# A change to a kernel

A Trainium2 kernel in raw Bass. Each change is traced through the code before it is run; then its result is given, and at the end why.

## The inputs

The reference program's inputs, by name, type and shape:

~~~text
L0_attn_x: float32 [2, 512, 256]
L0_attn_Wq: float32 [256, 256]
L0_attn_bq: float32 [256]
L0_attn_Wk: float32 [256, 256]
L0_attn_bk: float32 [256]
L0_attn_Wv: float32 [256, 256]
L0_attn_bv: float32 [256]
L0_ffn_gate_w: float32 [64, 256]
L0_ffn_w_gate_up: float32 [64, 352, 256]
L0_ffn_w_down: float32 [64, 256, 176]
L0_ffn_ws_gate_up: float32 [704, 256]
L0_ffn_ws_down: float32 [256, 352]
~~~

## The kernel

This version passes the check below. Parts that the changes do not touch are left out, as marked.

~~~python
from contextlib import ExitStack
import concourse.bass as bass
from concourse import mybir
P = 128
T, H = 1024, 256
NC = T // P
E, TOPK, F = 64, 6, 176
FS = 352
HEADS, D = 8, 32
HG = P // D
NG = H // P
SEQ_CHUNKS = 4
D16 = E // 2
ROW = H + E + D16
EXTRA = 1
TILES = E + EXTRA
RING = 16
TILE_BITS = 7
F1 = P
F2 = F - F1
W1C = 2 * 2 * F + H
Y_BUFS = 30
SCATTER_LAG = 3
SCATTER_SKIPPED = (1, 4, 7)
KS_SLOT = 2
BIG = 3.0e38
UNCHOSEN = 4096.0
SKIP = 8192
PAIRS = NC // 2
C32 = {}
_at = 0
for _n, _w in (("ident", P), ("dest_first", 1), ("mask8", 8), ("iota_e", E), ("iota_s", P), ("gc", NG), ("kscale", HEADS), ("qscale", NG * P), ("decay", HEADS * P)):
    C32[_n] = (_at, _at + _w)
    _at += _w
# ... lines 35 to 37 left out
AHEAD = 8
FIRST_LOADS = 12
WARM_UP = 14
PACE = 3
LOOP_PACE = 2
# ... lines 43 to 48 left out
def build(nc, x, wq, wkv, bq, bkv, gate, sgu, sdn, w1, w2, c32, c16, out):
    f32, f16, i32, i16 = mybir.dt.float32, mybir.dt.float16, mybir.dt.int32, mybir.dt.int16
    ALU = mybir.AluOpType
    ACT = mybir.ActivationFunctionType
    AX = mybir.AxisListType.X
    table = nc.dram_tensor("table", [T, ROW], f32, kind="Internal").ap()
    parts = nc.dram_tensor("parts", [T * TOPK, H], f32, kind="Internal").ap()
    with ExitStack() as ctx:
        def sb(name, shape, dt=f32):
            return ctx.enter_context(nc.sbuf_tensor(name, shape, dt))
        def sem(name):
            return ctx.enter_context(nc.semaphore(name))
        k32 = sb("k32", [P, C32W])
        k16 = sb("k16", [P, C16W], f16)
        def c_32(n):
            return k32[:, C32[n][0]:C32[n][1]]
        def c_16(n):
            return k16[:, C16[n][0]:C16[n][1]]
        ident = c_32("ident")
        def slab(name, words):
            return sb(name, [P, words])
        def view(s, at, *dims, dt=f32):
            n = 1
            for d in dims:
                n *= d
            v = s[:, at:at + n * mybir.dt.size(dt) // 4]
            if dt != f32:
                v = v.bitcast(dt)
            names = "abcd"[:len(dims)]
            return v.rearrange(f"p ({' '.join(names)}) -> p {' '.join(names)}", **dict(zip(names, dims)))
        tab_slab = slab("tab_slab", NC * ROW)
        tab = view(tab_slab, 0, NC, ROW)
        tab16 = view(tab_slab, 0, NC, 2 * ROW, dt=i16)
        x_again = view(tab_slab, 0, NC, H)
        x_slab = slab("x_slab", NC * H)
        x_sb = view(x_slab, 0, NC, H)
        qT = view(x_slab, 0, NG, T)
        xnT = sb("xnT", [P, NG, T])
        stats = sb("stats", [P, NC, 6])
        mv = sb("mv", [P, NC, 2])
        rs = sb("rs", [P, 4, NC])
        gate_sb = sb("gate_sb", [P, NG, E])
        early_w = slab("early_w", 3 * NG * H)
        wq_sb = view(early_w, 0, NG, H)
        wkv_sb = view(early_w, NG * H, NG, 2 * H)
        bq_sb = sb("bq_sb", [P, NG])
        bkv_sb = sb("bkv_sb", [P, 2 * H])
        sdn_sb = sb("sdn_sb", [P, 3, H])
        LG = NC * (E + 2)
        NE = NC * E
        route = slab("route", 2 * LG + 2 * NE)
        lg = view(route, 0, NC, E + 2)
        lgm = view(route, LG, NC, E + 2)
        ex = view(route, 2 * LG, NC, E)
        exm = view(route, 2 * LG + NE, NC, E)
        rank_i = sb("rank_i", [P, NE], i32)
        digits = slab("digits", AHEAD * ROW)
        lo_i = view(digits, 0, NE, dt=i32)
        hi_i = view(digits, NE, NE, dt=i32)
        lo_h = view(digits, 2 * NE, NE, dt=f16)
        hi_h = view(digits, 2 * NE + NE // 2, NE, dt=f16)
        ov_sel = view(route, NE, NC, E)
        dest = view(route, 0, NE)
        ov_hot = view(route, 2 * NE, NC, P, dt=f16)
        state = view(route, 0, SEQ_CHUNKS - 1, NG, P)
        st_new = view(route, (SEQ_CHUNKS - 1) * NG * P, SEQ_CHUNKS - 2, NG, P)
        rank_f = sb("rank_f", [P, NE])
        top8 = sb("top8", [P, NC, 8])
# ... lines 117 to 140 left out
        with nc.sbuf_tensor("w1_ring", [P, RING * W1C], f32) as ring:
            w1_sb = view(ring, 0, RING, W1C)
        with nc.sbuf_tensor("first_slots", [P, FIRST_LOADS * W1C], f32), \
                nc.sbuf_tensor("xn_hi", [P, NG, T], f32) as xn_hi, nc.sbuf_tensor("xn_lo0", [P, T], f32) as xn_lo0:
# ... lines 145 to 148 left out
        sdn_hi = sb("sdn_hi", [P, 3, H])
        pT = sb("pT", [P, 4, HG * P])
        end_of_ring = slab("end_of_ring", RING * W1C - 2 * NG * T - 6 * T - 3 * H - 4 * HG * P)
        with nc.sbuf_tensor("first_w2_slots", [P, FIRST_LOADS * H], f32), \
                nc.sbuf_tensor("wkv_lo", [P, NG, 2 * H], f32) as wkv_lo:
            pass
        w2_slab = slab("w2_slab", RING * H)
        w2_sb = view(w2_slab, 0, RING, H)
        ks = view(w2_slab, KS_SLOT * H, NC, H)
        stmp = view(w2_slab, (KS_SLOT + NC) * H, 2, 512)
        o_slots = (0, 1, KS_SLOT + NC + 4, KS_SLOT + NC + 5, *range(KS_SLOT + NC, KS_SLOT + NC + 4))
        o_parts = [w2_slab[:, n * H:(n + 1) * H] for n in o_slots]
        gcol = sb("gcol", [P, AHEAD], i32)
        rows = view(digits, 0, AHEAD, ROW)
        rows16 = view(digits, 0, AHEAD, 2 * ROW, dt=i16)
        xT_both = sb("xT_both", [P, 4, H])
        xT, xT_lo = xT_both[:, 0:2, :], xT_both[:, 2:4, :]
        wkv_hi = xT_both.rearrange("p (k a) h -> p k (a h)", k=NG)
        sdn_lo = xT_both[:, 0:3, :]
        sg = sb("sg", [P, 2, F])
        act_slab = slab("act_slab", 8 * P)
        act = view(act_slab, 0, 2, 2 * P)
        aT = view(act_slab, 4 * P, 2, 2 * P)
        total = view(act_slab, 0, 2, H)
        with nc.sbuf_tensor("xn_lo1", [P, T], f32) as xn_lo1:
            xn_lo = (xn_lo0, xn_lo1)
        product_slab = slab("product_slab", 4 * H)
        sprod = view(product_slab, 0, 2, 2 * H)
        kv = sb("kv", [P, NC, 2 * H])
        with nc.sbuf_tensor("one_hots", [P, 24 * NE // 2], f32) as hots:
            lo_hot = view(hots, 0, NC * 8, 16, 8, dt=f16)
            hi_hot = view(hots, 16 * NE // 2, 8, NC, E, dt=f16)
        w_split = slab("w_split", 6 * 4 * F)
        w_hi = view(w_split, 0, 4, 4 * F)
        w_lo = view(w_split, 4 * 4 * F, 2, 4 * F)
        part_sb = [view(slab_, at, 2, TOPK // 2, H)
                   for slab_, at in ((early_w, 0), (w_split, 0), (w_split, TOPK * H), (digits, 0))]
        sgu_sb = sb("sgu_sb", [P, NG, 2 * FS])
        end_of_hots = slab("end_of_hots", 3 * H)
        def blocks(s, first, count):
            return [s[:, first + n * H:first + (n + 1) * H] for n in range(count)]
        y_bufs = blocks(early_w, 0, 5) + blocks(product_slab, 0, 4) + blocks(route, 0, 2)
        y_bufs += blocks(route, 6 * H, 2) + blocks(early_w, 5 * H, 1) + blocks(route, 2 * H, 2)
        y_bufs += blocks(tab_slab, 0, NC * ROW // H) + blocks(end_of_hots, 0, 3)
        assert len(y_bufs) == Y_BUFS
        Y_PRODUCTS, Y_STATES, Y_SELECT = range(5, 9), (9, 10, 14, 15), (14, 15)
        banks = ctx.enter_context(nc.psum_tensor("ps", [P, 8, 512], f32))
        ps = [banks[:, b, :] for b in range(8)]
        pair_in = [sem(f"pair_in{q}") for q in range(PAIRS)]
        ident_in = sem("ident_in")
        c16_in = sem("c16_in")
        c32_in = sem("c32_in")
# ... lines 201 to 222 left out
        kv_ps, kv_sb = sem("kv_ps"), sem("kv_sb")
# ... lines 224 to 230 left out
        y_out = [sem(f"y_out{b}") for b in range(Y_BUFS)]
        dest_ready = sem("dest_ready")
        scol_ready, ov_dest_ready = sem("scol_ready"), sem("ov_dest_ready")
        parts_added = [sem(f"parts_added{q}") for q in range(PAIRS)]
        w2_zero = sem("w2_zero")
        ov_hot_ready, ov_list_ps, ov_idx_ready, ov_expert_ready = (
            sem("ov_hot_ready"), sem("ov_list_ps"), sem("ov_idx_ready"), sem("ov_expert_ready"))
        ov_rows_in, ov_w_in = sem("ov_rows_in"), sem("ov_w_in")
        x_again_in = sem("x_again_in")
        sgu_ps, stmp_sb = sem("sgu_ps"), sem("stmp_sb")
        kvb_ready, qs_ready, ks_ready = sem("kvb_ready"), sem("qs_ready"), sem("ks_ready")
        prod_sb, shi_sb, slo_sb = sem("prod_sb"), sem("shi_sb"), sem("slo_sb")
        sdn_hi_ready, sdn_lo_ready = sem("sdn_hi_ready"), sem("sdn_lo_ready")
        kT_ps, kT_sb = sem("kT_ps"), sem("kT_sb")
        s_ps, p_sb = sem("s_ps"), sem("p_sb")
        o_ps, st_ps, st_sb = sem("o_ps"), sem("st_ps"), sem("st_sb")
        total_ready, x_sum, res_sb, last_sb = sem("total_ready"), sem("x_sum"), sem("res_sb"), sem("last_sb")
        o_sb, state_zero = sem("o_sb"), sem("state_zero")
        st_sum = sem("st_sum")
        out_done = sem("out_done")
        waited = sem("waited")
        x_v = x.rearrange("(c p) h -> p c h", p=P)
        out_v = out.rearrange("(c p) h -> p c h", p=P)
        parts_v = parts.rearrange("(p c k) h -> p c k h", c=NC, k=TOPK)
        table_v = table.rearrange("(c p) h -> p c h", p=P)
        def rr(ap):
            return ap.bitcast(mybir.dt.float32r)
        def bc(ap, shape):
            return ap.unsqueeze(2).to_broadcast(shape)
        ov_steps = sem("ov_steps")
        LO_POOL = 3
        LISTED = (4,)
        def y_stores(b):
            return 16 * len(range(b, TILES, Y_BUFS))
        block = ctx.enter_context(nc.Block())
        @block.sync
        def _(sp):
            for n in range(4):
                sp.dma_start(x_sb[:, 2 * n:2 * n + 2, :], x_v[:, 2 * n:2 * n + 2, :]).then_inc(pair_in[n], 16)
            sp.dma_start(k32[:, 0:C32_FIRST], c32[:, 0:C32_FIRST]).then_inc(ident_in, 16)
            sp.dma_start(gate_sb[:], gate).then_inc(gate_in, 16)
            sp.dma_start(wq_sb[:], wq).then_inc(wq_in, 16)
# ... lines 273 to 277 left out
            def load_expert(slot, e):
                sp.dma_start(w1_sb[:, slot, :], w1[e, :, :]).then_inc(w_in[slot], 16)
                sp.dma_start(w2_sb[0:F2, slot, :], w2[e, :, :]).then_inc(w_in[slot], 16)
# ... lines 281 to 288 left out
            def slot_free(t):
                sp.wait_ge(y_ps, t + 1)
                sp.sem_inc(waited, 1)
            with sp.Fori(0, E // RING - 1) as i:
                for s in range(RING):
                    slot_free(i * RING + s)
                    sp.wait_ge(w_in[(s - LOOP_PACE) % RING], i * 32 + (64 if s >= LOOP_PACE else 32))
                    e = i * RING + (RING + s)
                    sp.dma_start(w1_sb[:, s, :], w1[bass.ds(e, 1), :, :].rearrange("a p c -> p (a c)"))\
# ... lines 298 to 330 left out
                        .then_inc(ov_w_in, 16)
            sp.wait_ge(y_ps, n_ov + TILES)
            sp.sem_inc(waited, 1)
            sp.wait_ge(y_out[0], n_ov * 16 + y_stores(0))
            sp.sem_inc(waited, 1)
            for b in range(1, Y_BUFS):
                sp.wait_ge(y_out[b], y_stores(b))
            for q in range(PAIRS):
                sp.dma_start(part_sb[q], parts_v[:, 2 * q:2 * q + 2, 0:TOPK // 2, :]).then_inc(pair_in[q], 16)
            for n in range(2):
                sp.dma_start(x_again[:, 4 * n:4 * n + 4, :], x_v[:, 4 * n:4 * n + 4, :]).then_inc(x_again_in, 16)
            for c in range(NC):
                if c < NC - 1:
                    sp.wait_ge(res_sb, c + 1)
                else:
                    sp.wait_ge(last_sb, 1)
                sp.dma_start(out_v[:, c, :], x_again[:, c, :]).then_inc(out_done, 16)
            sp.wait_ge(out_done, 16 * NC)
        @block.gpsimd
        def _(pool):
            nc.gpsimd.memset(zero[:], 0.0).then_inc(zero_ready, 1)
            nc.gpsimd.memset(silu_try[:], 0.0).then_inc(zero_ready, 1)
            nc.gpsimd.memset(w2_slab[:, 0:FIRST_LOADS * H], 0.0).then_inc(w2_zero, 1)
            nc.gpsimd.memset(act[:], 0.0).then_inc(zero_ready, 1)
            pool.wait_ge(xn_ready, NC)
            pool.dma_start(table_v[:, :, 0:H], tab[:, :, 0:H]).then_inc(table_out, 16)
            G = nc.gpsimd
# ... lines 358 to 373 left out
            pool.wait_ge(columns_ready, 2)
            pool.dma_start(table_v[:, :, H:ROW], tab[:, :, H:ROW]).then_inc(table_out, 16)
            pool.wait_ge(hot_ready, 2)
            nc.gpsimd.memset(rows[:], 0.0).then_inc(zero_ready, 1)
            pool.wait_ge(zero_ready, 4)
            pool.wait_ge(table_out, 32)
            def gather(r):
                pool.indirect_dma_start(
                    out=rows[:, r, :], out_offset=None, in_=table,
                    in_offset=bass.IndirectOffsetOnAxis(ap=gcol[:, r:r + 1], axis=0),
                    bounds_check=T - 1, oob_is_err=False).then_inc(rows_in[r], 16)
            pool.wait_ge(gcol_ready, 1)
            for r in range(AHEAD):
                gather(r)
            def fetch(t, k):
                pool.wait_ge(gcol_ready, t + 2)
                gather(k % AHEAD)
            def scatter(t):
                pool.wait_ge(scol_ready, t + 1)
                pool.wait_ge(y_sb, t + 1)
                pool.indirect_dma_start(
                    out=parts, out_offset=bass.IndirectOffsetOnAxis(ap=scol[:, t:t + 1], axis=0),
                    in_=y_bufs[t % Y_BUFS], in_offset=None, bounds_check=T * TOPK - 1,
                    oob_is_err=False).then_inc(y_out[t % Y_BUFS], 16)
            scattered = 0
            for t in range(TILES - AHEAD):
# ... lines 400 to 407 left out
            with pool.If(n_ov > 0):
                with pool.Fori(0, n_ov) as j:
                    pool.wait_ge(ov_idx_ready, j + 1)
                    pool.sem_inc(waited, 1)
                    pool.indirect_dma_start(
                        out=rows[:, 0, :], out_offset=None, in_=table,
                        in_offset=bass.IndirectOffsetOnAxis(ap=ov_idx[:, 0:1], axis=0),
                        bounds_check=T - 1, oob_is_err=False).then_inc(ov_rows_in, 16)
                    pool.wait_ge(y_sb, j + (TILES + 1))
                    pool.wait_ge(ov_dest_ready, j + 1)
                    pool.sem_inc(waited, 1)
                    pool.indirect_dma_start(
                        out=parts, out_offset=bass.IndirectOffsetOnAxis(ap=ov_idx[:, 1:2], axis=0),
                        in_=y_bufs[0], in_offset=None, bounds_check=T * TOPK - 1,
                        oob_is_err=False).then_inc(y_out[0], 16)
            for q in range(PAIRS):
                pool.wait_ge(pair_in[q], 32)
                pool.dma_start(part_sb[q], parts_v[:, 2 * q:2 * q + 2, TOPK // 2:TOPK, :], accum_op=ALU.add)\
                    .then_inc(parts_added[q], 16)
            for c in range(NC - 1):
                pool.wait_ge(o_sb, c + 1)
                pool.wait_ge(x_sum, c // 2 + 1)
                G.tensor_tensor(x_again[:, c, :], o_parts[c], x_again[:, c, :], ALU.add).then_inc(res_sb, 1)
        @block.scalar
        def _(act_e):
            act_e.wait_ge(var_ready, 1)
# ... lines 434 to 464 left out
            def split_w(i, k):
                t = i * RING + k
                act_e.wait_ge(w_in[k % RING], i * 32 + 32 * (k // RING + 1))
                if not (isinstance(t, int) and t < 4):
                    act_e.wait_ge(gu_ps, t - 3)
                nc.scalar.copy(rr(w_hi[:, k % 4, :]), w1_sb[:, k % RING, 0:4 * F]).then_inc(whi_sb, 1)
            def evac_xT(t, k):
                act_e.wait_ge(xT_ps, t + 1)
                if not (isinstance(t, int) and t < 2):
                    act_e.wait_ge(gu_ps, t - 1)
                nc.scalar.copy(rr(xT[:, k % 2, :]), ps[k % 2][:, 0:H]).then_inc(xT_sb, 1)
            def silu(t, k):
                act_e.wait_ge(gu_ps, t + 1)
                if not (isinstance(t, int) and t < 2):
                    act_e.wait_ge(act_sb, t - 1)
                nc.scalar.activation(sg[:, k % 2, :], ps[2 + k % 2][:, 0:F], ACT.Silu).then_inc(sg_sb, 1)
            def evac_aT(t, k):
                act_e.wait_ge(aT_ps, t + 1)
                if not (isinstance(t, int) and t < 2):
                    act_e.wait_ge(y_ps, t - 1)
                nc.scalar.copy(aT[:, k % 2, :], ps[4 + k % 2][:, 0:2 * P]).then_inc(aT_sb, 1)
            def evac_y(t):
                act_e.wait_ge(y_ps, t + 1)
                if t >= Y_BUFS:
                    act_e.wait_ge(y_out[t % Y_BUFS], 16 * (t // Y_BUFS))
                nc.scalar.copy(y_bufs[t % Y_BUFS], ps[6 + t % 2][:, 0:H]).then_inc(y_sb, 1)
            for c in range(NC):
                act_e.wait_ge(kv_ps, c + 1)
# ... lines 493 to 501 left out
            def expert_act(i, k, ahead=3):
                t = i * RING + k
                if not (isinstance(t, int) and t < 2):
                    evac_y(t - 2)
                if ahead >= 3:
                    split_w(i, k + 3)
                if ahead >= 1:
                    silu(t + 1, k + 1)
                if ahead >= 2:
                    evac_xT(t + 2, k)
                evac_aT(t, k)
# ... lines 513 to 518 left out
            with act_e.If(n_ov > 0):
                with act_e.Fori(0, n_ov) as j:
# ... lines 521 to 529 left out
                    act_e.wait_ge(y_out[0], j * 16 + y_stores(0))
                    nc.scalar.copy(y_bufs[0], ps[6][:, 0:H]).then_inc(y_sb, 1)
            act_e.wait_ge(y_ps, n_ov + TILES)
            act_e.wait_ge(kvb_ready, NC)
            act_e.wait_ge(shared_in, 96)
            def scale_k(h, chunks):
                nc.scalar.activation(ks[:, chunks, h * D:(h + 1) * D], kv[:, chunks, h * D:(h + 1) * D], ACT.Identity,
                                     scale=c_32("kscale")[:, h:h + 1]).then_inc(ks_ready, 1)
# ... lines 538 to 540 left out
            def high_product(n):
                rows_n = P if n % 3 < 2 else last
                act_e.wait_ge(prod_sb, n + 1)
                nc.scalar.copy(rr(sact_hi[0:rows_n, n % 3, (n // 3) * 512:(n // 3 + 1) * 512]),
                               sprod[0:rows_n, n % 2, :]).then_inc(shi_sb, 1)
            for n in range(6):
                act_e.wait_ge(sgu_ps, n + 1)
# ... lines 548 to 563 left out
            def evac_state(c, g):
                m = c % SEQ_CHUNKS
                act_e.wait_ge(st_ps, NG * (c - c // SEQ_CHUNKS) + g + 1)
                if c >= SEQ_CHUNKS:
                    act_e.wait_ge(st_sum, NG * max(m, 1))
                    if m == 0:
                        act_e.wait_ge(o_ps, 2 * 2)
                for h in range(HG):
                    rows_h, cols_h = slice(h * D, (h + 1) * D), slice(h * D, (h + 1) * D)
                    dst = state[rows_h, 0, g, cols_h] if m == 0 else st_new[rows_h, m - 1, g, cols_h]
                    ins = nc.scalar.copy(dst, ps[6 + g][rows_h, cols_h])
                ins.then_inc(st_sb, 1)
            def evac_o(c):
                act_e.wait_ge(o_ps, 2 * (c + 1))
                nc.scalar.copy(o_parts[c], ps[4 + c % 2][:, 0:H]).then_inc(o_sb, 1)
            act_e.wait_ge(state_zero, 2)
            act_e.wait_ge(prod_sb, 6)
# ... lines 581 to 588 left out
        def _(dve):
            step = [0]
            def link(ins):
                step[0] += 1
                ins.then_inc(dve_step, 1)
                dve.wait_ge(dve_step, step[0])
            V = nc.vector
            for c in range(NC):
                if c % 2 == 0:
                    dve.wait_ge(pair_in[c // 2], 16)
                ins = V.bn_stats(stats[:, c, :], x_sb[:, c, :])
            link(ins)
            for c in range(NC):
                ins = V.bn_aggr(mv[:, c, :], stats[:, c, :])
            link(ins)
            V.tensor_scalar(rs[:, 0, :], mv[:, :, 1], 1e-5, None, ALU.add).then_inc(var_ready, 1)
            dve.wait_ge(std_ready, 1)
            link(V.reciprocal(rs[:, 2, :], rs[:, 1, :]))
            link(V.tensor_tensor(rs[:, 3, :], rs[:, 2, :], rs[:, 2, :], ALU.mult))
            link(V.scalar_tensor_tensor(rs[:, 3, :], rs[:, 3, :], -0.5, rs[:, 0, :], ALU.mult, ALU.mult))
            link(V.scalar_tensor_tensor(rs[:, 2, :], rs[:, 3, :], 1.5, rs[:, 2, :], ALU.add, ALU.mult))
# ... lines 610 to 624 left out
            link(V.tensor_scalar(neg_max[:], top8[:, :, 0], -1.0, None, ALU.mult))
            V.memset(top8[:, :, TOPK:8], BIG).then_inc(shifted_ready, 1)
            dve.wait_ge(shifted_ready, 1)
            for c in range(NC):
# ... lines 629 to 634 left out
            flat = chosen[:].rearrange("p c e -> p (c e)")
            V.tensor_tensor_scan(dest, flat, flat, c_32("dest_first"), ALU.add, ALU.max).then_inc(dest_ready, 1)
            dve.wait_ge(rank_ps, 1)
            link(V.scalar_tensor_tensor(rank_i[:], chosen[:].rearrange("p c e -> p (c e)"), -UNCHOSEN, ps[5][:],
# ... lines 639 to 663 left out
            def indices(lst, tmp, g_out):
                link(V.tensor_scalar(tmp, lst, 0.0, float(SKIP + 1), ALU.is_equal, ALU.mult))
                return V.scalar_tensor_tensor(g_out, lst, -1.0, tmp, ALU.add, ALU.add)
            link(indices(ps[4][:, 0:E], pad[:, 0:E], gidx[:, 0:E]))
            V.tensor_copy(gcol[:], gidx[:, 0:AHEAD]).then_inc(gcol_ready, 1)
            V.tensor_copy(rank_f[:], rank_i[:])
            dve.wait_ge(rank_ps, 2)
# ... lines 671 to 673 left out
            link(V.tensor_tensor_scan(ov[:, 1, :], ov_ones[:], ov[:, 0, :], 0.0, ALU.mult, ALU.add))
            V.tensor_scalar(ov_n[:], ov[0:1, 1, E - 1:E], float(-EXTRA), 0.0, ALU.add, ALU.max).then_inc(ov_ready, 1)
            V.tensor_tensor(ov[:, 2, :], ov[:, 1, :], ov[:, 0, :], ALU.subtract).then_inc(counts_read, 1)
            dve.wait_ge(counts_read, 1)
            def gate_up(t, k, comb):
                dve.wait_ge(sg_sb, t + 1)
                if not (isinstance(t, int) and t < 2):
                    dve.wait_ge(aT_ps, t - 1)
                V.scalar_tensor_tensor(act[:, k % 2, 0:F], ps[2 + k % 2][:, F:2 * F], comb, sg[:, k % 2, :],
                                       ALU.mult, ALU.mult).then_inc(act_sb, 1)
            def w_low(t, k):
                dve.wait_ge(whi_sb, t + 1)
                if not (isinstance(t, int) and t < 2):
                    dve.wait_ge(gu_ps, t - 1)
                V.tensor_tensor(rr(w_lo[:, k % 2, :]), w1_sb[:, k % RING, 0:4 * F], w_hi[:, k % 4, :],
                                ALU.subtract).then_inc(wlo_sb, 1)
            def x_low(t, k):
                dve.wait_ge(xT_sb, t + 1)
                V.tensor_tensor(rr(xT_lo[:, k % 2, :]), ps[k % 2][:, 0:H], xT[:, k % 2, :], ALU.subtract)\
                    .then_inc(xlo_sb, 1)
            def extra_expert(n, chained):
                chained(V.tensor_scalar(ov_one[:, n, :], ov[:, 1, :], ov_j[:], None, ALU.is_gt))
                chained(V.scalar_tensor_tensor(ov_one[:, n, :], ov[:, 2, :], ov_j[:], ov_one[:, n, :],
                                               ALU.is_le, ALU.mult))
                chained(V.tensor_tensor(ov[:, 3, :], ov_one[:, n, :], c_32("iota_e"), ALU.mult))
                chained(V.tensor_reduce(ov_s[:, 0:1], ov[:, 3, :], AX, ALU.add))
                V.tensor_copy(ov_e[:, n:n + 1], ov_s[0:1, 0:1]).then_inc(ov_expert_ready, 1)
            def extra_base(n, chained):
                chained(V.tensor_tensor(ov[:, 3, :], ov_one[:, n, :], ov[:, 2, :], ALU.mult))
                chained(V.tensor_reduce(ov_s[:, 1:2], ov[:, 3, :], AX, ALU.add))
                chained(V.scalar_tensor_tensor(ov_first[:, n:n + 1], ov_s[:, 1:2], float(-P), ov_base[:],
                                               ALU.mult, ALU.add))
                V.tensor_scalar(ov_j[:], ov_j[:], 1.0, None, ALU.add)
                chained(V.tensor_scalar(ov_base[:], ov_base[:], float(P), None, ALU.add))
            def extra_select(n, chained):
                chained(V.tensor_tensor(ov_sel[:], rank_f[:].rearrange("p (c e) -> p c e", e=E),
                                        ov_one[:, n, :].unsqueeze(1).to_broadcast([P, NC, E]), ALU.mult))
            def extra_place(n, chained):
                chained(V.tensor_reduce(ov_rank[:], ov_sel[:], AX, ALU.add))
                chained(V.tensor_scalar(ov_adj[:], ov_rank[:], ov_first[:, n:n + 1], None, ALU.subtract))
            def hot_half(n):
                part, shape = slice(n * (NC // 2), (n + 1) * (NC // 2)), [P, NC // 2, P]
                return V.tensor_tensor(ov_hot[:, part, :], c_32("iota_s").unsqueeze(1).to_broadcast(shape),
                                       bc(ov_adj[:, part], shape), ALU.is_equal)
            def extra_hot(n, chained):
                hot_half(0)
            def extra_hot_rest(n, chained):
                hot_half(1).then_inc(ov_hot_ready, 1)
            def extra_weight(r, n, chained):
                chained(V.tensor_tensor(ov_comb[:], rows[:, r, H:H + E], ov_one[:, n, :], ALU.mult))
                chained(V.tensor_reduce(ov_s[:, 4:5], ov_comb[:], AX, ALU.add))
            def extra_dest(r, n, chained):
                chained(V.tensor_tensor(ov_comb[:], rows16[:, r, 2 * (H + E):2 * ROW], ov_one[:, n, :], ALU.mult))
                chained(V.tensor_reduce(ov_s[:, 5:6], ov_comb[:], AX, ALU.add))
            def extra_indices(n, bank):
                dve.wait_ge(ov_list_ps, n + 1)
                lst = bank[:, H:H + 1]
                link(indices(lst, pad[:, E + n:E + n + 1], gidx[:, E + n:E + n + 1]))
            def bias_kv(c):
                part = kv[:, c, :] if isinstance(c, int) else kv[:, bass.ds(c, 1), :].rearrange("p a h -> p (a h)")
                V.tensor_tensor(part, part, bkv_sb[:], ALU.add).then_inc(kvb_ready, 1)
            pieces = (extra_expert, extra_base, extra_select, extra_place, extra_hot, extra_hot_rest)
            w_low(0, 0)
            dve.wait_ge(kv_ps, NC)
            V.memset(w2_slab[:, FIRST_LOADS * H:RING * H], 0.0).then_inc(w2_zero, 1)
            x_low(0, 0)
            dve.wait_ge(zero_ready, 3)
# ... lines 741 to 766 left out
            PIECES_FROM, BIAS_FROM, BIAS_EVERY = 6, 16, 4
# ... lines 768 to 779 left out
                def olink(ins):
                    count[0] += 1
                    ins.then_inc(ov_steps, 1)
                    dve.wait_ge(ov_steps, j * OV_LINKS + count[0])
# ... lines 784 to 802 left out
            OV_LINKS = 16
# ... lines 804 to 810 left out
            def low_product(n):
                rows_n = P if n % 3 < 2 else last
                cols = slice((n // 3) * 512, (n // 3 + 1) * 512)
                dve.wait_ge(shi_sb, n + 1)
                V.tensor_tensor(rr(sact_lo[0:rows_n, n % 3, cols]), sprod[0:rows_n, n % 2, :],
                                sact_hi[0:rows_n, n % 3, cols], ALU.subtract).then_inc(slo_sb, 1)
            def scale_q(g):
                V.tensor_tensor(qsT[:, g, :].rearrange("p (c i) -> p c i", i=P),
                                qT[:, g, :].rearrange("p (c i) -> p c i", i=P),
                                c_32("qscale")[:, g * P:(g + 1) * P].unsqueeze(1).to_broadcast([P, NC, P]),
                                ALU.mult).then_inc(qs_ready, 1)
            def sum_parts(q):
                pair = slice(2 * q, 2 * q + 2)
                dve.wait_ge(parts_added[q], 16)
                if q >= 1:
                    dve.wait_ge(x_sum, q)
                link(V.tensor_tensor(total[:], part_sb[q][:, :, 0, :], part_sb[q][:, :, 1, :], ALU.add))
                V.tensor_tensor(total[:], total[:], part_sb[q][:, :, 2, :], ALU.add).then_inc(total_ready, 1)
                if q == 0:
                    dve.wait_ge(x_again_in, 32)
                dve.wait_ge(total_ready, q + 1)
                V.tensor_tensor(x_again[:, pair, :], total[:], x_again[:, pair, :], ALU.add).then_inc(x_sum, 1)
            def finish(c):
                dve.wait_ge(o_sb, c + 1)
                dve.wait_ge(x_sum, PAIRS)
                V.tensor_tensor(x_again[:, c, :], o_parts[c], x_again[:, c, :], ALU.add).then_inc(last_sb, 1)
            LAST_SUMS = [[], [], [], [0], [1], [2], [3], []]
            def decayed(c):
                dve.wait_ge(s_ps, c + 1)
                for g in range(NG):
                    u = 2 * c + g
                    if u >= 4:
                        dve.wait_ge(o_ps, u - 3)
                    V.tensor_tensor(pT[:, u % 4, :].rearrange("p (h i) -> p h i", i=P),
                                    banks[:, 0:HG, g * P:(g + 1) * P],
                                    c_32("decay")[:, g * HG * P:(g + 1) * HG * P].rearrange("p (h i) -> p h i", i=P),
                                    ALU.mult).then_inc(p_sb, 1)
# ... lines 848 to 877 left out
            def sum_state(c):
                m = c % SEQ_CHUNKS
                if c >= SEQ_CHUNKS and m == 1:
                    dve.wait_ge(o_ps, 2 * SEQ_CHUNKS)
                for g in range(NG):
                    dve.wait_ge(st_sb, NG * (c - c // SEQ_CHUNKS) + g + 1)
                    if m == 2:
                        dve.wait_ge(st_sum, NG * (c // SEQ_CHUNKS) * 2 + g + 1)
                    V.scalar_tensor_tensor(state[:, m, g, :], state[:, m - 1, g, :], c_32("gc")[:, g:g + 1],
                                           st_new[:, m - 1, g, :], ALU.mult, ALU.add).then_inc(st_sum, 1)
            decayed(0)
            for c in range(NC):
                if c + 1 < NC:
                    decayed(c + 1)
                for n in LAST_SUMS[c]:
                    sum_parts(n)
                if (c + 1) % SEQ_CHUNKS in (1, 2):
                    sum_state(c + 1)
            finish(NC - 1)
        @block.tensor
        def _(pe):
            mm = nc.tensor.matmul
            pe.wait_ge(zero_ready, 1)
            for _ in range(WARM_UP):
                mm(ps[7][:, 0:H], zero[:, 0:P], zero[:], start=True, stop=True)
            pe.wait_ge(ident_in, 16)
            for c in range(NC):
# ... lines 905 to 919 left out
            def q_unit(m):
                g, n = m // 2, m % 2
                if m >= 2:
                    pe.wait_ge(q_sb, m - 1)
                for k in range(NG):
                    ins = mm(ps[m % 2][:], wq_sb[:, k, g * P:(g + 1) * P], xnT[:, k, n * 512:(n + 1) * 512],
                             start=(k == 0), stop=(k == NG - 1))
                ins.then_inc(q_ps, 1)
# ... lines 928 to 944 left out
            def kv_chunk(c):
                if c >= 4:
                    pe.wait_ge(kv_sb, c - 3)
                part = slice(c * P, (c + 1) * P)
                for k in range(NG):
                    passes = ((xn_hi[:, k, part], wkv_hi), (xn_lo[k][:, part], wkv_hi), (xn_hi[:, k, part], wkv_lo))
                    for n, (a, b) in enumerate(passes):
                        ins = mm(ps[c % 4][:], rr(a), rr(b[:, k, :]), start=(k == 0 and n == 0),
                                 stop=(k == NG - 1 and n == 2))
                ins.then_inc(kv_ps, 1)
# ... lines 955 to 970 left out
            def trans_x(t, k, rows_sem, rows_val, r):
                pe.wait_ge(rows_sem, rows_val)
                if not (isinstance(t, int) and t < 2):
                    pe.wait_ge(xlo_sb, t - 1)
                for h in range(NG):
                    ins = nc.tensor.transpose(ps[k % 2][:, h * P:(h + 1) * P], rows[:, r, h * P:(h + 1) * P], ident)
                ins.then_inc(xT_ps, 1)
# ... lines 978 to 991 left out
            def trans_act(t, k):
                pe.wait_ge(act_sb, t + 1)
                if not (isinstance(t, int) and t < 2):
                    pe.wait_ge(aT_sb, t - 1)
                for h in range(2):
                    ins = nc.tensor.transpose(ps[4 + k % 2][:, h * P:(h + 1) * P],
                                              act[:, k % 2, h * P:(h + 1) * P], ident)
                ins.then_inc(aT_ps, 1)
            def token_list(bank):
                for c in range(NC):
                    ins = mm(bank[:, H:H + 1], ov_hot[:, c, :], k16[:, C16["tokc"][0] + c:C16["tokc"][0] + c + 1],
                             start=(c == 0), stop=(c == NC - 1))
                ins.then_inc(ov_list_ps, 1)
            def down(t, k, slot, listed=None):
                if not (isinstance(t, int) and t < 2):
                    pe.wait_ge(y_sb, t - 1)
                if listed is not None:
                    pe.wait_ge(ov_hot_ready, listed + 1)
                    token_list(ps[6 + k % 2])
                pe.wait_ge(aT_sb, t + 1)
                mm(ps[6 + k % 2][:, 0:H], aT[:, k % 2, 0:P], w1_sb[:, slot, 4 * F:W1C], start=True, stop=False)
                mm(ps[6 + k % 2][:, 0:H], aT[:, k % 2, P:2 * P], w2_sb[:, slot, :],
                   start=False, stop=True).then_inc(y_ps, 1)
            pe.wait_ge(kv_sb, NC)
            pe.wait_ge(gcol_ready, 1)
            trans_x(0, 0, rows_in[0], 16, 0)
            gate_up(0, 0, 0, w_in[0], 32)
            trans_x(1, 1, rows_in[1], 16, 1)
            def expert_pe(i, k, ahead=2, first=False, listed=None):
                t = i * RING + k
                if ahead >= 1:
                    k1 = k + 1
                    gate_up(t + 1, k1, k1 % RING, w_in[k1 % RING], i * 32 + 32 * (k1 // RING + 1))
                if ahead >= 2:
                    k2 = k + 2
                    trans_x(t + 2, k2, rows_in[k2 % AHEAD], i * (16 * (RING // AHEAD)) + 16 * (k2 // AHEAD + 1),
                            k2 % AHEAD)
                trans_act(t, k)
                if not first:
                    down(t - 1, k - 1, (k - 1) % RING, listed)
# ... lines 1032 to 1074 left out
            def scores(c):
                if c >= 1:
                    pe.wait_ge(p_sb, 2 * c)
                for g in range(NG):
                    at = g * P
                    for h in range(HG):
                        rows_h = slice(h * D, (h + 1) * D)
                        ins = mm(ps[h][:, at:at + P], kT[rows_h, g, c * P:(c + 1) * P],
                                 qT[rows_h, g, c * P:(c + 1) * P], start=True, stop=True)
                ins.then_inc(s_ps, 1)
            def shared_down(c):
                if c >= 2:
                    pe.wait_ge(o_sb, c - 1)
                if c % 4 == 0:
                    pe.wait_ge(slo_sb, 3 if c < 4 else 6)
                for f in range(3):
                    fw = P if f < 2 else FS - 2 * P
                    for n, (a, b) in enumerate(((sact_hi, sdn_hi), (sact_lo, sdn_hi), (sact_hi, sdn_lo))):
                        mm(ps[4 + c % 2][:, 0:H], rr(a[0:fw, f, c * P:(c + 1) * P]), rr(b[0:fw, f, :]),
                           start=(f == 0 and n == 0), stop=False)
            def states(c):
                m = c % SEQ_CHUNKS
                if m >= SEQ_CHUNKS - 1:
                    return
                done = NG * (c - c // SEQ_CHUNKS)
                for g in range(NG):
                    if c >= 1:
                        pe.wait_ge(st_sb, done - NG + g + 1)
                    mm(ps[6 + g][:, 0:P], ks[:, c, g * P:(g + 1) * P], kv[:, c, H + g * P:H + (g + 1) * P],
                       start=True, stop=True).then_inc(st_ps, 1)
            def outputs(c):
                m = c % SEQ_CHUNKS
# ... lines 1107 to 1138 left out
def _constants():
# ... lines 1140 to 1147 left out
    a["iota_e"] = np.tile(np.arange(E), (P, 1))
    a["iota_s"] = np.tile(np.arange(P), (P, 1))
# ... lines 1150 to 1165 left out
def kernel(**inputs):
# ... lines 1167 to 1169 left out
    v = {n.replace("L0_attn_", "").replace("L0_ffn_", ""): np.asarray(a) for n, a in inputs.items()}
    def halves(w):
        return np.ascontiguousarray(w.reshape(NG, P, -1).transpose(1, 0, 2))
    c32, c16 = _constants()
# ... lines 1174 to 1190 left out
    args = [nc.dram_tensor(f"in_{n}", a.shape, mybir.dt.from_np(a.dtype), kind="ExternalInput").ap()
            for n, a in arrays.items()]
    out = nc.dram_tensor("out", (T, H), mybir.dt.float32, kind="ExternalOutput").ap()
# ... lines 1194 to 1197 left out
~~~

## The check

Each version is built for the chip and then run in the instruction-level simulator with its race detector on. The run must end, and the outputs must be finite and agree with the reference within bounds. A version can fail by a data race, a semaphore race, a deadlock, NaN or inf, wrong values, a read of memory that it has not written, or a refusal by the build. The simulator fills memory that was never written with NaN and refuses most reads of bytes that still belong to an earlier tile.

## Change 1, to the kernel above

~~~diff
--- before.py
+++ after.py
@@ -27,6 +27,7 @@
 UNCHOSEN = 4096.0
 SKIP = 8192
 PAIRS = NC // 2
+PAIR_BUFS = 3
 C32 = {}
 _at = 0
 for _n, _w in (("ident", P), ("dest_first", 1), ("mask8", 8), ("iota_e", E), ("iota_s", P), ("gc", NG), ("kscale", HEADS), ("qscale", NG * P), ("decay", HEADS * P)):
@@ -76,10 +77,12 @@
                 v = v.bitcast(dt)
             names = "abcd"[:len(dims)]
             return v.rearrange(f"p ({' '.join(names)}) -> p {' '.join(names)}", **dict(zip(names, dims)))
-        tab_slab = slab("tab_slab", NC * ROW)
+        long_slab = slab("long_slab", 3 * NG * H + NC * ROW + AHEAD * ROW)
+        early_w = long_slab[:, 0:3 * NG * H]
+        tab_slab = long_slab[:, 3 * NG * H:3 * NG * H + NC * ROW]
+        digits = long_slab[:, 3 * NG * H + NC * ROW:]
         tab = view(tab_slab, 0, NC, ROW)
         tab16 = view(tab_slab, 0, NC, 2 * ROW, dt=i16)
-        x_again = view(tab_slab, 0, NC, H)
         x_slab = slab("x_slab", NC * H)
         x_sb = view(x_slab, 0, NC, H)
         qT = view(x_slab, 0, NG, T)
@@ -88,7 +91,6 @@
         mv = sb("mv", [P, NC, 2])
         rs = sb("rs", [P, 4, NC])
         gate_sb = sb("gate_sb", [P, NG, E])
-        early_w = slab("early_w", 3 * NG * H)
         wq_sb = view(early_w, 0, NG, H)
         wkv_sb = view(early_w, NG * H, NG, 2 * H)
         bq_sb = sb("bq_sb", [P, NG])
@@ -102,7 +104,6 @@
         ex = view(route, 2 * LG, NC, E)
         exm = view(route, 2 * LG + NE, NC, E)
         rank_i = sb("rank_i", [P, NE], i32)
-        digits = slab("digits", AHEAD * ROW)
         lo_i = view(digits, 0, NE, dt=i32)
         hi_i = view(digits, NE, NE, dt=i32)
         lo_h = view(digits, 2 * NE, NE, dt=f16)
@@ -149,6 +150,7 @@
         sdn_hi = sb("sdn_hi", [P, 3, H])
         pT = sb("pT", [P, 4, HG * P])
         end_of_ring = slab("end_of_ring", RING * W1C - 2 * NG * T - 6 * T - 3 * H - 4 * HG * P)
+        x_again = view(end_of_ring, 0, NC, H)
         with nc.sbuf_tensor("first_w2_slots", [P, FIRST_LOADS * H], f32), \
                 nc.sbuf_tensor("wkv_lo", [P, NG, 2 * H], f32) as wkv_lo:
             pass
@@ -158,6 +160,7 @@
         stmp = view(w2_slab, (KS_SLOT + NC) * H, 2, 512)
         o_slots = (0, 1, KS_SLOT + NC + 4, KS_SLOT + NC + 5, *range(KS_SLOT + NC, KS_SLOT + NC + 4))
         o_parts = [w2_slab[:, n * H:(n + 1) * H] for n in o_slots]
+        o_pairs = [view(w2_slab, n * H, 2, H) for n in o_slots[::2]]
         gcol = sb("gcol", [P, AHEAD], i32)
         rows = view(digits, 0, AHEAD, ROW)
         rows16 = view(digits, 0, AHEAD, 2 * ROW, dt=i16)
@@ -169,11 +172,9 @@
         act_slab = slab("act_slab", 8 * P)
         act = view(act_slab, 0, 2, 2 * P)
         aT = view(act_slab, 4 * P, 2, 2 * P)
-        total = view(act_slab, 0, 2, H)
+        res = view(act_slab, 0, 2, 2, H)
         with nc.sbuf_tensor("xn_lo1", [P, T], f32) as xn_lo1:
             xn_lo = (xn_lo0, xn_lo1)
-        product_slab = slab("product_slab", 4 * H)
-        sprod = view(product_slab, 0, 2, 2 * H)
         kv = sb("kv", [P, NC, 2 * H])
         with nc.sbuf_tensor("one_hots", [P, 24 * NE // 2], f32) as hots:
             lo_hot = view(hots, 0, NC * 8, 16, 8, dt=f16)
@@ -181,20 +182,21 @@
         w_split = slab("w_split", 6 * 4 * F)
         w_hi = view(w_split, 0, 4, 4 * F)
         w_lo = view(w_split, 4 * 4 * F, 2, 4 * F)
-        part_sb = [view(slab_, at, 2, TOPK // 2, H)
-                   for slab_, at in ((early_w, 0), (w_split, 0), (w_split, TOPK * H), (digits, 0))]
+        part_sb = [view(s_, at, 2, TOPK * H) for s_, at in ((w_split, 0), (long_slab, 0), (long_slab, 2 * TOPK * H))]
         sgu_sb = sb("sgu_sb", [P, NG, 2 * FS])
-        end_of_hots = slab("end_of_hots", 3 * H)
+        end_of_hots = slab("end_of_hots", 7 * H)
+        sprod = view(end_of_hots, 3 * H, 2, 2 * H)
+        halves = view(end_of_hots, 0, 2, 3 * H)
         def blocks(s, first, count):
             return [s[:, first + n * H:first + (n + 1) * H] for n in range(count)]
-        y_bufs = blocks(early_w, 0, 5) + blocks(product_slab, 0, 4) + blocks(route, 0, 2)
-        y_bufs += blocks(route, 6 * H, 2) + blocks(early_w, 5 * H, 1) + blocks(route, 2 * H, 2)
+        y_bufs = blocks(early_w, 0, 5) + blocks(end_of_hots, 3 * H, 4) + blocks(route, 0, 2)
+        y_bufs += blocks(route, 2 * H, 2) + blocks(route, 6 * H, 2) + blocks(early_w, 5 * H, 1)
         y_bufs += blocks(tab_slab, 0, NC * ROW // H) + blocks(end_of_hots, 0, 3)
         assert len(y_bufs) == Y_BUFS
-        Y_PRODUCTS, Y_STATES, Y_SELECT = range(5, 9), (9, 10, 14, 15), (14, 15)
+        Y_PRODUCTS, Y_STATES, Y_SELECT = range(5, 9), (9, 10, 11, 12), (11, 12)
         banks = ctx.enter_context(nc.psum_tensor("ps", [P, 8, 512], f32))
         ps = [banks[:, b, :] for b in range(8)]
-        pair_in = [sem(f"pair_in{q}") for q in range(PAIRS)]
+        x_in = [sem(f"x_in{n}") for n in range(4)]
         ident_in = sem("ident_in")
         c16_in = sem("c16_in")
         c32_in = sem("c32_in")
@@ -231,7 +233,8 @@
         y_out = [sem(f"y_out{b}") for b in range(Y_BUFS)]
         dest_ready = sem("dest_ready")
         scol_ready, ov_dest_ready = sem("scol_ready"), sem("ov_dest_ready")
-        parts_added = [sem(f"parts_added{q}") for q in range(PAIRS)]
+        parts_in = [sem(f"parts_in{n}") for n in range(PAIR_BUFS)]
+        parts_read = sem("parts_read")
         w2_zero = sem("w2_zero")
         ov_hot_ready, ov_list_ps, ov_idx_ready, ov_expert_ready = (
             sem("ov_hot_ready"), sem("ov_list_ps"), sem("ov_idx_ready"), sem("ov_expert_ready"))
@@ -244,14 +247,14 @@
         kT_ps, kT_sb = sem("kT_ps"), sem("kT_sb")
         s_ps, p_sb = sem("s_ps"), sem("p_sb")
         o_ps, st_ps, st_sb = sem("o_ps"), sem("st_ps"), sem("st_sb")
-        total_ready, x_sum, res_sb, last_sb = sem("total_ready"), sem("x_sum"), sem("res_sb"), sem("last_sb")
+        sum_ready, res_sb = sem("sum_ready"), sem("res_sb")
         o_sb, state_zero = sem("o_sb"), sem("state_zero")
         st_sum = sem("st_sum")
         out_done = sem("out_done")
         waited = sem("waited")
         x_v = x.rearrange("(c p) h -> p c h", p=P)
         out_v = out.rearrange("(c p) h -> p c h", p=P)
-        parts_v = parts.rearrange("(p c k) h -> p c k h", c=NC, k=TOPK)
+        parts_v = parts.rearrange("(p c k) h -> p c (k h)", c=NC, k=TOPK)
         table_v = table.rearrange("(c p) h -> p c h", p=P)
         def rr(ap):
             return ap.bitcast(mybir.dt.float32r)
@@ -266,7 +269,7 @@
         @block.sync
         def _(sp):
             for n in range(4):
-                sp.dma_start(x_sb[:, 2 * n:2 * n + 2, :], x_v[:, 2 * n:2 * n + 2, :]).then_inc(pair_in[n], 16)
+                sp.dma_start(x_sb[:, 2 * n:2 * n + 2, :], x_v[:, 2 * n:2 * n + 2, :]).then_inc(x_in[n], 16)
             sp.dma_start(k32[:, 0:C32_FIRST], c32[:, 0:C32_FIRST]).then_inc(ident_in, 16)
             sp.dma_start(gate_sb[:], gate).then_inc(gate_in, 16)
             sp.dma_start(wq_sb[:], wq).then_inc(wq_in, 16)
@@ -331,21 +334,26 @@
                         .then_inc(ov_w_in, 16)
             sp.wait_ge(y_ps, n_ov + TILES)
             sp.sem_inc(waited, 1)
+            sp.dma_start(x_again[:], x_v).then_inc(x_again_in, 16)
             sp.wait_ge(y_out[0], n_ov * 16 + y_stores(0))
             sp.sem_inc(waited, 1)
             for b in range(1, Y_BUFS):
                 sp.wait_ge(y_out[b], y_stores(b))
-            for q in range(PAIRS):
-                sp.dma_start(part_sb[q], parts_v[:, 2 * q:2 * q + 2, 0:TOPK // 2, :]).then_inc(pair_in[q], 16)
+            def load_parts(q):
+                b = q % PAIR_BUFS
+                sp.dma_start(part_sb[b], parts_v[:, 2 * q:2 * q + 2, :]).then_inc(parts_in[b], 16)
+            for q in range(PAIR_BUFS):
+                load_parts(q)
+            for q in range(PAIR_BUFS, PAIRS):
+                sp.wait_ge(parts_read, q - PAIR_BUFS + 1)
+                load_parts(q)
+            for q in range(PAIRS - 1):
+                sp.wait_ge(res_sb, q + 1)
+                sp.dma_start(out_v[:, 2 * q:2 * q + 2, :], res[:, q % 2, :, :]).then_inc(out_done, 16)
             for n in range(2):
-                sp.dma_start(x_again[:, 4 * n:4 * n + 4, :], x_v[:, 4 * n:4 * n + 4, :]).then_inc(x_again_in, 16)
-            for c in range(NC):
-                if c < NC - 1:
-                    sp.wait_ge(res_sb, c + 1)
-                else:
-                    sp.wait_ge(last_sb, 1)
-                sp.dma_start(out_v[:, c, :], x_again[:, c, :]).then_inc(out_done, 16)
-            sp.wait_ge(out_done, 16 * NC)
+                sp.wait_ge(res_sb, PAIRS + n)
+                sp.dma_start(out_v[:, NC - 2 + n, :], res[:, (PAIRS - 1) % 2, n, :]).then_inc(out_done, 16)
+            sp.wait_ge(out_done, 16 * (PAIRS + 1))
         @block.gpsimd
         def _(pool):
             nc.gpsimd.memset(zero[:], 0.0).then_inc(zero_ready, 1)
@@ -420,14 +428,6 @@
                         out=parts, out_offset=bass.IndirectOffsetOnAxis(ap=ov_idx[:, 1:2], axis=0),
                         in_=y_bufs[0], in_offset=None, bounds_check=T * TOPK - 1,
                         oob_is_err=False).then_inc(y_out[0], 16)
-            for q in range(PAIRS):
-                pool.wait_ge(pair_in[q], 32)
-                pool.dma_start(part_sb[q], parts_v[:, 2 * q:2 * q + 2, TOPK // 2:TOPK, :], accum_op=ALU.add)\
-                    .then_inc(parts_added[q], 16)
-            for c in range(NC - 1):
-                pool.wait_ge(o_sb, c + 1)
-                pool.wait_ge(x_sum, c // 2 + 1)
-                G.tensor_tensor(x_again[:, c, :], o_parts[c], x_again[:, c, :], ALU.add).then_inc(res_sb, 1)
         @block.scalar
         def _(act_e):
             act_e.wait_ge(var_ready, 1)
@@ -595,7 +595,7 @@
             V = nc.vector
             for c in range(NC):
                 if c % 2 == 0:
-                    dve.wait_ge(pair_in[c // 2], 16)
+                    dve.wait_ge(x_in[c // 2], 16)
                 ins = V.bn_stats(stats[:, c, :], x_sb[:, c, :])
             link(ins)
             for c in range(NC):
@@ -820,21 +820,27 @@
                                 c_32("qscale")[:, g * P:(g + 1) * P].unsqueeze(1).to_broadcast([P, NC, P]),
                                 ALU.mult).then_inc(qs_ready, 1)
             def sum_parts(q):
-                pair = slice(2 * q, 2 * q + 2)
-                dve.wait_ge(parts_added[q], 16)
+                part, pair = part_sb[q % PAIR_BUFS], res[:, q % 2, :, :]
                 if q >= 1:
-                    dve.wait_ge(x_sum, q)
-                link(V.tensor_tensor(total[:], part_sb[q][:, :, 0, :], part_sb[q][:, :, 1, :], ALU.add))
-                V.tensor_tensor(total[:], total[:], part_sb[q][:, :, 2, :], ALU.add).then_inc(total_ready, 1)
-                if q == 0:
-                    dve.wait_ge(x_again_in, 32)
-                dve.wait_ge(total_ready, q + 1)
-                V.tensor_tensor(x_again[:, pair, :], total[:], x_again[:, pair, :], ALU.add).then_inc(x_sum, 1)
-            def finish(c):
+                    dve.wait_ge(sum_ready, q)
+                dve.wait_ge(parts_in[q % PAIR_BUFS], 16 * (q // PAIR_BUFS + 1))
+                V.tensor_tensor(halves, part[:, :, 0:3 * H], part[:, :, 3 * H:6 * H], ALU.add).then_inc(parts_read, 1)
+                dve.wait_ge(parts_read, q + 1)
+                link(V.tensor_tensor(halves[:, :, 0:H], halves[:, :, 0:H], halves[:, :, H:2 * H], ALU.add))
+                if q >= 2:
+                    dve.wait_ge(out_done, 16 * (q - 1))
+                V.tensor_tensor(pair, halves[:, :, 0:H], halves[:, :, 2 * H:3 * H], ALU.add).then_inc(sum_ready, 1)
+            def finish(q):
+                dve.wait_ge(o_sb, 2 * q + 2)
+                dve.wait_ge(sum_ready, q + 1)
+                V.tensor_tensor(res[:, q % 2, :, :], res[:, q % 2, :, :], o_pairs[q], ALU.add).then_inc(res_sb, 1)
+            def finish_one(c):
+                one = res[:, (c // 2) % 2, c % 2, :]
                 dve.wait_ge(o_sb, c + 1)
-                dve.wait_ge(x_sum, PAIRS)
-                V.tensor_tensor(x_again[:, c, :], o_parts[c], x_again[:, c, :], ALU.add).then_inc(last_sb, 1)
-            LAST_SUMS = [[], [], [], [0], [1], [2], [3], []]
+                dve.wait_ge(sum_ready, PAIRS)
+                V.tensor_tensor(one, one, o_parts[c], ALU.add).then_inc(res_sb, 1)
+            LAST_SUMS = [[], [], [], [(sum_parts, 0)], [(finish, 0), (sum_parts, 1)], [(finish, 1), (sum_parts, 2)],
+                         [(finish, 2), (sum_parts, 3)], [(finish_one, 6)]]
             def decayed(c):
                 dve.wait_ge(s_ps, c + 1)
                 for g in range(NG):
@@ -889,11 +895,11 @@
             for c in range(NC):
                 if c + 1 < NC:
                     decayed(c + 1)
-                for n in LAST_SUMS[c]:
-                    sum_parts(n)
+                for what, n in LAST_SUMS[c]:
+                    what(n)
                 if (c + 1) % SEQ_CHUNKS in (1, 2):
                     sum_state(c + 1)
-            finish(NC - 1)
+            finish_one(NC - 1)
         @block.tensor
         def _(pe):
             mm = nc.tensor.matmul
@@ -1087,11 +1093,14 @@
                     pe.wait_ge(o_sb, c - 1)
                 if c % 4 == 0:
                     pe.wait_ge(slo_sb, 3 if c < 4 else 6)
+                if c == 0:
+                    pe.wait_ge(x_again_in, 16)
+                mm(ps[4 + c % 2][:, 0:H], ident, x_again[:, c, :], start=True, stop=False)
                 for f in range(3):
                     fw = P if f < 2 else FS - 2 * P
                     for n, (a, b) in enumerate(((sact_hi, sdn_hi), (sact_lo, sdn_hi), (sact_hi, sdn_lo))):
                         mm(ps[4 + c % 2][:, 0:H], rr(a[0:fw, f, c * P:(c + 1) * P]), rr(b[0:fw, f, :]),
-                           start=(f == 0 and n == 0), stop=False)
+                           start=False, stop=False)
             def states(c):
                 m = c % SEQ_CHUNKS
                 if m >= SEQ_CHUNKS - 1:
~~~

### Trace

1. Hunks, in the diff's order.
 - `PAIR_BUFS = 3`.
 - `long_slab` joins `early_w`, `tab_slab` and `digits`; `x_again` leaves `tab_slab` for `end_of_ring`.
 - `o_pairs` views `w2_slab`; `res` replaces `total` in `act_slab`.
 - `product_slab` goes; `end_of_hots` grows to 7*H and holds `sprod` and `halves`.
 - `part_sb` becomes three buffers; `y_bufs`, `Y_STATES` and `Y_SELECT` are reordered.
 - `pair_in` becomes `x_in`; `parts_in[3]`, `parts_read` and `sum_ready` are new; `parts_added`, `total_ready`, `x_sum` and `last_sb` go.
 - SP loads x earlier, loads whole parts, and stores pairs from `res` on `out_done`.
 - The Pool accumulate and residual adds go.
 - DVE: new `sum_parts`, `finish`, `finish_one`, `LAST_SUMS`.
 - PE: an identity matmul adds x into bank 4 + c%2.

2. Sizes. ROW = 256+64+32 = 352. `long_slab` is 1536+2816+2816 = 7168 words, the sum of its parts. `part_sb[1]` covers 0..3072 and `part_sb[2]` covers 3072..6144; both fit. `part_sb[0]` takes 3072 of `w_split`'s 4224. Removing `product_slab` (1024 words) and adding 4*H to `end_of_hots` cancels. The buffer count is 5+4+2+2+2+1+11+3 = 30, so the assert holds.

3. `x_again` in `end_of_ring`: W1C = 960, and 15360-4096-6144-768-2048 = 2304 words, enough for 2048. It covers words of the last w1 slots. Are those slots still being read when x arrives? The load follows `sp.wait_ge(y_ps, n_ov + TILES)`, after all down matmuls; those depend through `gu_ps` on the weight splits. Closed for the expert readers.

4. The `y_bufs` reorder. `ov_sel` is route 512..1024, which is now buffers 11 and 12, matching `Y_SELECT`. `state` and `st_new` occupy route 0..1280; buffers 9 to 12 cover 0..1024, matching `Y_STATES`; 1024..1280 holds no buffer. Buffers 13 and 14 sit at 1536..2048, clear of `ov_hot` at 1024..1536. Does buffer 11, now filled at tile 11 instead of 14, hit `ov_sel` in use? With `PIECES_FROM` = 6, six pieces at one per tile would put the reading `extra_place` at tile 9, and `evac_y(11)` needs `y_ps` 12, which depends on DVE's `gate_up` of tile 11. The schedule in `expert_dve` is partly left out, so this rests on the shown constants; no fault is shown.

5. `halves` is `end_of_hots` 0..1536 and `sprod` is 768..1792: they overlap. Can the first `sum_parts` destroy a product ACT still reads? `low_product(n)` waits `shi_sb` n+1, so DVE has seen all six ACT reads before the final loop. The scatters out of buffers 5..8 and 27..29 end before SP's `y_out` waits, which precede the parts loads and hence `parts_in`. Closed.

6. The parts buffers. Loads q = 0,1,2 use their own `parts_in[b]`. Load 3 reuses buffer 0 after `parts_read` >= 1, posted by the only instruction reading it. DVE waited `parts_in[0]` at 16 before that read, and waits 32 for q = 3. One load per semaphore is in flight. Closed.

7. The PE addition. One x DMA supplies `x_again_in`, and `pe.wait_ge(x_again_in, 16)` is its full count. The operands are [128,128] and [128,256] fp32, and the output is half a bank. The identity matmul has `start=True` and the following ones `start=False`, so x is added once; the bank is freed by `o_sb` c-1. `outputs` is partly left out.

8. Output arithmetic and progress. `o_slots[::2]` is 0, 14, 10, 12, each followed by its neighbour, so pairs match. `res_sb` reaches 3 after `finish(0..2)`, then 4 and 5, matching SP's waits; five stores total 80 = 16*(PAIRS+1). `finish(1)` at c = 5 needs `o_sb` 4 and `finish(2)` at c = 6 needs 6, both chunks earlier than the loop's own. No circular wait is visible.

9. Reuse of `res`. Stores 0, 1 and 2 all increment one semaphore: `sp.dma_start(out_v[:, 2 * q:2 * q + 2, :], res[:, q % 2, :, :]).then_inc(out_done, 16)`. SP waits only on `res_sb` between them, not on a store's completion. `sum_parts(2)` overwrites `res` slot 0 after `dve.wait_ge(out_done, 16 * (q - 1))`, that is `out_done` >= 16, meant to say store 0 has finished reading.

10. Can store 1 be in flight at that wait? `LAST_SUMS[5]` is `finish(1)` then `sum_parts(2)`. `finish(1)` posts `res_sb` = 2, on which SP issues store 1, possibly while store 0 is unfinished. No edge makes store 1 wait for DVE's `out_done` wait: that wait comes after the instruction releasing store 1. So both stores may add to `out_done` while DVE waits for 16. At q = 3 the pattern repeats: `LAST_SUMS[6]` runs `finish(2)`, releasing store 2, and then DVE waits 32 with stores 1 and 2 possibly pending.

11. Does sharing the SP queue order the increments? The Trainium skill's DMA page says a DMA's 16 counts come from engines finishing independently, that completion is not FIFO per issuing engine, and that with two DMAs in flight on one semaphore a wait for the first may be filled by the second's early counts. So 16 can be made of a mix, or of store 1 alone. The wait can be met by different increments, and `res` slot 0 could be rewritten during store 0's read. The waits for `table_out` 32 and for the final `out_done` 80 ask for the whole total; this one does not.

12. Weighing. Sizes, aliases, PE accumulation and parts buffers close on the printed lines. The failing place is the intermediate `out_done` wait in `sum_parts(2)`, first met at c = 5. The unordered increments are in the structure on every schedule, while the resulting overwrite of `res` is only possible and follows from the same wait. The forecast is a semaphore race on `out_done`.

Verdict before the run: it fails with a semaphore race (chance of passing: 15 in 100).

### Result

The version failed with a data race.

~~~text
RaceCondition: Single-core race (core 0)
WRITE(kv) without proper synchronization with prior op READ(xn_lo1) which is PE instruction #81, but this WRITE is only synchronized with PE instructions through #76.
Prior Instruction I-3601 :  PE Matmult out=[dt.float32@ps_set+512:[[4096, 128], [1, 512]]] in=[dt.float32r@xT_both_set+512:[[1024, 128], [1, 512]], dt.float32r@xn_lo1_set+128:[[1024, 128], [1, 128]]] start_tensor_calc=False stop_tensor_calc=False tile_size=(128, 128) tile_position=(0, 0) 
Current Instruction I-1252 : ACT TensorCopy wait:S[kv_ps]>=1 out=[dt.float32@kv_set:[[4096, 128], [1, 512]]] in=[dt.float32@ps_set:[[4096, 128], [1, 512]]]  update:S[kv_sb]++1
~~~

## Trying a fix

ACT's first copy into `kv`, released by `kv_ps` >= 1, overwrites `xn_lo1`. It is ordered after PE #76, the sixth matmul of `kv_chunk(0)`; #81 is the fifth of `kv_chunk(1)`, reading tokens from 128. Scoped `xn_lo1` (T = 1024 words) used to lie under `product_slab` (4*H). Removing that slab put `kv` there. Growing `end_of_hots` balances only the total. A repair can return `xn_lo1` to memory free until every kv matmul ends. Words 3*H..7*H of `end_of_hots` now hold `sprod` and buffers 5 to 8, as `product_slab` did, and start at 4224+1408+768 = 6400, past `one_hots`' 6144. Separately, steps 9 to 11 hold: store 1's increment follows neither the `out_done` wait nor store 0's increments, so each `res` slot gets its own semaphore.

~~~diff
--- before.py
+++ after.py
@@ -174,6 +174,4 @@
         aT = view(act_slab, 4 * P, 2, 2 * P)
         res = view(act_slab, 0, 2, 2, H)
-        with nc.sbuf_tensor("xn_lo1", [P, T], f32) as xn_lo1:
-            xn_lo = (xn_lo0, xn_lo1)
         kv = sb("kv", [P, NC, 2 * H])
         with nc.sbuf_tensor("one_hots", [P, 24 * NE // 2], f32) as hots:
@@ -185,4 +183,7 @@
         part_sb = [view(s_, at, 2, TOPK * H) for s_, at in ((w_split, 0), (long_slab, 0), (long_slab, 2 * TOPK * H))]
         sgu_sb = sb("sgu_sb", [P, NG, 2 * FS])
+        with nc.sbuf_tensor("below_xn_lo1", [P, 3 * H], f32), \
+                nc.sbuf_tensor("xn_lo1", [P, T], f32) as xn_lo1:
+            xn_lo = (xn_lo0, xn_lo1)
         end_of_hots = slab("end_of_hots", 7 * H)
         sprod = view(end_of_hots, 3 * H, 2, 2 * H)
@@ -251,5 +252,5 @@
         o_sb, state_zero = sem("o_sb"), sem("state_zero")
         st_sum = sem("st_sum")
-        out_done = sem("out_done")
+        out_done = [sem(f"out_done{n}") for n in range(2)]
         waited = sem("waited")
         x_v = x.rearrange("(c p) h -> p c h", p=P)
@@ -350,9 +351,11 @@
             for q in range(PAIRS - 1):
                 sp.wait_ge(res_sb, q + 1)
-                sp.dma_start(out_v[:, 2 * q:2 * q + 2, :], res[:, q % 2, :, :]).then_inc(out_done, 16)
+                sp.dma_start(out_v[:, 2 * q:2 * q + 2, :], res[:, q % 2, :, :]).then_inc(out_done[q % 2], 16)
             for n in range(2):
                 sp.wait_ge(res_sb, PAIRS + n)
-                sp.dma_start(out_v[:, NC - 2 + n, :], res[:, (PAIRS - 1) % 2, n, :]).then_inc(out_done, 16)
-            sp.wait_ge(out_done, 16 * (PAIRS + 1))
+                sp.dma_start(out_v[:, NC - 2 + n, :], res[:, (PAIRS - 1) % 2, n, :])\
+                    .then_inc(out_done[(PAIRS - 1) % 2], 16)
+            sp.wait_ge(out_done[0], 32)
+            sp.wait_ge(out_done[1], 48)
         @block.gpsimd
         def _(pool):
@@ -829,5 +832,5 @@
                 link(V.tensor_tensor(halves[:, :, 0:H], halves[:, :, 0:H], halves[:, :, H:2 * H], ALU.add))
                 if q >= 2:
-                    dve.wait_ge(out_done, 16 * (q - 1))
+                    dve.wait_ge(out_done[q % 2], 16 * (q // 2))
                 V.tensor_tensor(pair, halves[:, :, 0:H], halves[:, :, 2 * H:3 * H], ALU.add).then_inc(sum_ready, 1)
             def finish(q):
~~~

`xn_lo1` again shares words only with later users, and SBUF totals stay put. For q = 2 and 3 DVE waits for 16 on its slot's semaphore, whose next store needs the later `res_sb`. Final counts are 32 for stores 0 and 2, and 48 for store 1 plus two single chunks. One semaphore is added, but the change had removed more. The remaining risk is in left-out waits on the reordered buffers and on `sprod`. Chance of passing: 80 in 100.

The patched version passed the check.

The run confirms the patched layout and semaphores together in the simulator; the patched version was not run on a chip. The patch cures the reported race by giving `xn_lo1` bytes apart from `kv`, and keeps everything the change set out to do, `halves` over `sprod` included. The `out_done` hunk removes the shared count with no wait too many, but no run tested it alone, so its need rests on the code.

## Why change 1 failed

The code decides this by allocation order: a scoped tensor's bytes go to whatever is allocated next. Before change 1 that was a slab of exactly the same size, first written after the kv matmuls, and it kept `kv` clear. A count covers only the work ordered before its increment, and each `kv_chunk` posts one, after its last matmul.

The second rule is for `out_done`: an increment that a wait did not count is safe only when ordered after the wait or after the increments that it counted.

A chip would be harmed (not run). The Trainium skill says engines run independently and that unsynchronised access to one memory is a hazard. Beyond timing, `pe.wait_ge(kv_sb, c - 3)` makes chunk 5 wait for two evacuations. If they proceed chunk by chunk, the second fills words 512 to 1023, so chunks 5 to 7 would read kv values in place of `xn_lo1`, the k = 1 part of the low half of xn.

The trace in hindsight. Step 2 went wrong. It wrote that "Removing `product_slab` (1024 words) and adding 4*H to `end_of_hots` cancels". The total does cancel, but the words moved from before `kv` to behind `sgu_sb`, so `kv` and `one_hots` shifted. The step took an unchanged total for unchanged aliases, although the `with` for `xn_lo1` stands just above the deleted slab. Step 12's claim that aliases "close on the printed lines" falls with it.

The `out_done` finding of steps 9 to 11 stands on the code and on the Trainium skill's rule about two DMAs in flight on one semaphore, but no run shows it: the failing run stopped at the kv race, so what step 12 called "The failing place" is not the one that it met. In the patched version `out_done[q % 2]` gives each `res` slot its own semaphore, and the slot's next store follows DVE's wait.

To carry over. When a change deletes, moves or resizes a slab that follows a scoped, already released tensor, recompute which later tensors now get those bytes, and check that the first write of each is ordered after the released tensor's last read; an equal total size does not settle it.
